# A change to a kernel

A Trainium2 kernel in raw Bass. Each change is traced through the code before it is run; then its result is given, and at the end why.

## The inputs

From the reference program:

~~~python
kernel_name = 'mk_xattn_ffn_d1_seqx_r8_f024b9'
~~~

The reference program's inputs, by name, type and shape:

~~~text
x: float32 [8, 256, 256]
ctx_512: float32 [8, 64, 64]
L0_xattn_Wq: float32 [256, 256]
L0_xattn_Wkv_expand: float32 [512, 64]
L0_xattn_Wout: float32 [256, 256]
L0_ffn_w1: float32 [1024, 256]
L0_ffn_g1: float32 [256]
L0_ffn_w2: float32 [1024, 256]
L0_ffn_g2: float32 [256]
L0_ffn_w3: float32 [256, 1024]
L0_ffn_g3: float32 [1024]
~~~

## The kernel

This version passes the check below. Parts that the changes do not touch are left out, as marked.

~~~python
import concourse.bass as bass
from concourse import mybir
from contextlib import ExitStack
fp32 = mybir.dt.float32
bf16 = mybir.dt.bfloat16
i16 = mybir.dt.int16
fp16 = mybir.dt.float16
ALU = mybir.AluOpType
ACT = mybir.ActivationFunctionType
AX = mybir.AxisListType
P = 128
ROUND = 1.5 * 2.0 ** 23
HALF_STEP = 2.0 ** -24
MASKED = -1.0e35
CLIP = 1e-4
def need(engine, semaphore, value):
    if value > 0:
        engine.wait_ge(semaphore, value)
def build_program(nc, x_d, xT_d, ctxT_d, wqT_d, wkvT_d, woutT_d, w1T_d, g1_d, w2T_d, g2_d, w3T_d, g3_d, out_d):
    B, S, D = x_d.shape
    L = ctxT_d.shape[0]
    SK = ctxT_d.shape[1] // (2 * B)
    H = w1T_d.shape[1]
    NH = 16
    HD = D // NH
    TB = S // P
    DC = D // P
    HC = H // P
    HPC = NH // DC
    PR = HPC // 2
    BD = TB * D
    NT = B * TB
    WN = H * D // P
    stack = ExitStack()
    with stack:
        def sb(name, shape, dt=fp32):
            return stack.enter_context(nc.sbuf_tensor(name, shape, dt))
        def bank(name, columns=512):
            return stack.enter_context(nc.psum_tensor(name, [P, columns], fp32))
        def sem(name):
            return stack.enter_context(nc.semaphore(name))
# ... lines 42 to 46 left out
        wkvT = sb("wkvT", [L, 2 * D])
        ctxT = sb("ctxT", [L, B, 2, SK])
        w_in = sb("w_in", [P, 3 * WN])
# ... lines 50 to 54 left out
        ones = sb("ones", [P, P])
# ... lines 56 to 63 left out
        kT = sb("kT", [P, DC, B * SK])
        v_all = sb("v_all", [P, B, D])
        k_diag = sb("k_diag", [P, 2, DC, PR, SK])
        v_pair = sb("v_pair", [P, 2, 2 * PR, 2, HD])
        neg_half = sb("neg_half", [P, TB])
        ln_bn = sb("ln_bn", [P, B, TB, 6])
        ln_mv = sb("ln_mv", [P, B, TB, 2])
        ln_ve = sb("ln_ve", [P, B, TB])
        ln_rstd = sb("ln_rstd", [P, B, TB])
# ... lines 73 to 75 left out
        probs = sb("probs", [P, TB, NH * SK])
        half_sum = sb("half_sum", [P, TB, NH, SK // 2])
        row_sum = sb("row_sum", [P, TB, NH])
        recip = sb("recip", [P, TB, NH])
# ... lines 80 to 83 left out
        abs_sum = sb("abs_sum", [P, 3])
        w_s = sb("w_s", [P, 3])
        w_tmp = sb("w_tmp", [P, 8, 3])
        w_inv = sb("w_inv", [P, 3])
# ... lines 88 to 94 stand in the diff
        fb_ve = sb("fb_ve", [P, B, TB])
        fb_a = sb("fb_a", [P, B, TB])
        fb_127a = sb("fb_127a", [P, B, TB])
        u = sb("u", [P, 2, TB, 2, D])
        u_max = sb("u_max", [P, B, TB, 2])
        um_x = sb("um_x", [P, B, TB, 2])
        m_x = sb("m_x", [P, B, TB, 2])
        rm_x = sb("rm_x", [P, B, TB, 2])
        qs_x = sb("qs_x", [P, B, TB, 2])
        dq_x = sb("dq_x", [P, B, TB, 2])
        root_x = sb("root_x", [P, B, TB, 2])
        bound_x = sb("bound_x", [P, B, TB, 2])
        q_x = sb("q_x", [P, TB, 2, D], fp16)
        xqT = sb("xqT", [P, NT, 2 * DC, P], fp16)
        gate = w_in[:, 0:2 * H].rearrange("p (t h) -> p t h", t=2)
        c_h = w_in[:, 2 * H:4 * H].rearrange("p (t h) -> p t h", t=2)
# ... lines 111 to 124 left out
        wide = bank("wide", 2048)
        bank4, bank5, bank6, bank7 = bank("bank4"), bank("bank5"), bank("bank6"), bank("bank7")
        halves = (bank6, bank7)
        down_banks = (bank4, bank7)
        GROUPS = ((0, 1), (1, 2), (2, 4), (4, 8))
        x_in = [sem(f"x_in{i}") for i in range(len(GROUPS))]
# ... lines 131 to 143 stand in the diff
        scores_done, max_ready, shifted, probs_ready, half_ready, sums_ready, recip_ready, recip_wide = map(sem, (
            "scores_done", "max_ready", "shifted", "probs_ready", "half_ready", "sums_ready", "recip_ready",
            "recip_wide"))
        sel_sum, sel_ready, rest_ready, parts_ready, maxT_done, maxT_ready = map(sem, (
            "sel_sum", "sel_ready", "rest_ready", "parts_ready", "maxT_done", "maxT_ready"))
        pT_done, pT_ready, pv_done, rT_done, rT_ready, attnT_ready, wo_done, res_done = map(sem, (
# ... lines 150 to 156 stand in the diff
            "um_scaled", "mx_ready", "rmx_ready", "qsx_ready", "dqx_ready", "rootx_ready", "boundx_ready"))
        qx_ready = sem("qx_ready")
        xqT_landed = (sem("xqT_landed_even"), sem("xqT_landed_odd"))
        up1_done, up2_done, gate_ready, hh_ready, sq_ready, c_ready, last_c_ready, cm_ready = map(sem, (
            "up1_done", "up2_done", "gate_ready", "hh_ready", "sq_ready", "c_ready", "last_c_ready", "cm_ready"))
        bound_ready, ms_ready, r_ready, rmh_ready, qsh_ready, dqh_ready = map(sem, (
            "bound_ready", "ms_ready", "r_ready", "rmh_ready", "qsh_ready", "dqh_ready"))
        qh_ready, down_done, y_ready = map(sem, ("qh_ready", "down_done", "y_ready"))
        hT_landed = (sem("hT_landed_even"), sem("hT_landed_odd"))
        stored = (sem("stored_even"), sem("stored_odd"))
        def top_half(ap):
            return ap.bitcast(bf16).rearrange("p (n two) -> p n two", two=2)[:, :, 1]
        def live(b):
            return 0 <= b < B
# ... lines 171 to 176 left out
        with nc.Block() as block:
            @block.sync
            def _(sp):
                def load_x(i):
                    first, end = GROUPS[i]
                    sp.dma_start(x_sb[:, first * BD:end * BD].rearrange("p (n d) -> p n d", d=D),
                                 x_d[first:end].rearrange("b (t p) d -> p (b t) d", p=P)).then_inc(x_in[i], 16)
                def load_xT(i):
                    first, end = GROUPS[i]
                    sp.dma_start(xT[:, :, first * S:end * S],
                                 xT_d[:, first * S:end * S].rearrange("(c p) n -> p c n", p=P)).then_inc(xT_in[i], 16)
                def load_w(i, w):
# ... lines 189 to 196 stand in the diff
                sp.dma_start(woutT[:], woutT_d.rearrange("(c p) o -> p c o", p=P)).then_inc(wout_ld, 16)
                load_xT(2)
                load_x(2)
                load_w(1, w2T_d)
                load_w(2, w3T_d)
                sp.dma_start(g12[:, 0, :], g1_d.partition_broadcast(P)).then_inc(g12_ld, 16)
                sp.dma_start(g12[:, 1, :], g2_d.partition_broadcast(P)).then_inc(g12_ld, 16)
                load_xT(3)
                load_x(3)
                sp.dma_start(g3b[:], g3_d.partition_broadcast(P)).then_inc(g3_ld, 16)
                def tokens_T(b):
                    need(sp, qx_ready, 2 * b + 2)
                    sp.dma_start_transpose(xqT[:, b * TB:(b + 1) * TB, :, :].rearrange("p t n k -> p (t n) k"),
                                           q_x[:].rearrange("p t w d -> p (t w d)")).then_inc(xqT_landed[b % 2], 16)
                def hidden_T(T, t):
                    sp.wait_ge(qh_ready, T + 1)
                    need(sp, down_done, T - 1)
                    sp.dma_start_transpose(hT[:, t, :, :], q_h[:, t, :]).then_inc(hT_landed[t], 16)
                def store(T, t):
                    sp.wait_ge(y_ready, T + 1)
# ... lines 217 to 229 left out
                for t in range(TB):
                    sp.wait_ge(stored[t], 16 * B)
            @block.gpsimd
            def _(pool):
                g = nc.gpsimd
                g.memset(ones[:], 1.0).then_inc(warm_set, 1)
# ... lines 236 to 254 left out
                g.tensor_tensor(out=head_in[:], in0=head_of[:, 0:PR], in1=head_of[:, PR:HPC],
                                op=ALU.add).then_inc(sel_in_set, 1)
                g.affine_select(out=ident_h[:], in_=ident_h[:], compare_op=ALU.is_equal, fill=0.0, base=0,
                                pattern=[[-1, P]], channel_multiplier=1).then_inc(mask_set, 1)
                g.affine_select(out=ident_s[:], in_=ident_s[:], compare_op=ALU.is_equal, fill=0.0, base=-SK,
                                pattern=[[-1, P]], channel_multiplier=1).then_inc(mask_set, 1)
                g.affine_select(out=mask_h[:], in_=mask_h[:], compare_op=ALU.is_ge, fill=MASKED, base=0,
                                pattern=[[0, HPC], [-1, SK]], channel_multiplier=1).then_inc(mask_set, 1)
                g.affine_select(out=mask_s[:], in_=mask_s[:], compare_op=ALU.is_ge, fill=MASKED, base=-SK,
                                pattern=[[0, HPC], [-1, SK]], channel_multiplier=1).then_inc(mask_set, 1)
                g.affine_select(out=key_half[:, 0:1], in_=key_half[:, 0:1], compare_op=ALU.is_ge, fill=0.0,
                                base=SK - 1, pattern=[[0, 1]], channel_multiplier=-1)
                g.affine_select(out=key_half[:, 1:2], in_=key_half[:, 1:2], compare_op=ALU.is_ge, fill=0.0,
                                base=-SK, pattern=[[0, 1]], channel_multiplier=1).then_inc(small_set, 1)
                def keys(b):
                    need(pool, scores_done, 2 * (b - 1))
                    n = 1 if b == 0 else DC
                    g.tensor_tensor(
                        out=k_diag[:, b % 2, 0:n, :, :],
                        in0=kT[:, 0:n, b * SK:(b + 1) * SK].unsqueeze(2).to_broadcast([P, n, PR, SK]),
# ... lines 275 to 291 stand in the diff
                        need(pool, probs_ready, 2 * b + t + 1)
                        e = probs[:, t, :].rearrange("p (n h k) -> p n h k", h=2, k=SK // 2)
                        last = g.tensor_tensor(out=half_sum[:, t, :, :], in0=e[:, :, 0, :], in1=e[:, :, 1, :],
                                               op=ALU.add)
                    last.then_inc(half_ready, 1)
                def factor(b):
                    need(pool, b_stats, b + 1)
                    g.tensor_scalar(fb_ve[:, b, :], fb_mv[:, b, :, 1], 1.0 + 1e-8, 1e-13, ALU.mult,
                                    ALU.add).then_inc(b_ve, 1)
                    need(pool, b_ve, b + 1)
                    g.tensor_tensor(out=fb_a[:, b, :], in0=fb_ve[:, b, :], in1=neg_half[:], op=ALU.pow).then_inc(b_a, 1)
                    need(pool, b_a, b + 1)
                    g.tensor_scalar(fb_127a[:, b, :], fb_a[:, b, :], 127 * HALF_STEP, None, ALU.mult).then_inc(b_127a, 1)
                def token_scales(b):
                    need(pool, u_max_ready, b + 1)
                    g.tensor_tensor(out=um_x[:, b, :, :], in0=u_max[:, b, :, :],
                                    in1=fb_a[:, b, :].unsqueeze(2).to_broadcast([P, TB, 2]),
                                    op=ALU.mult).then_inc(um_scaled, 1)
                    need(pool, um_scaled, b + 1)
                    g.tensor_scalar(m_x[:, b, :, :], um_x[:, b, :, :], CLIP, None, ALU.max).then_inc(mx_ready, 1)
                def token_quant_scales(b):
                    need(pool, b_127a, b + 1)
                    need(pool, rmx_ready, b + 1)
                    g.tensor_tensor(out=qs_x[:, b, :, :], in0=rm_x[:, b, :, :],
                                    in1=fb_127a[:, b, :].unsqueeze(2).to_broadcast([P, TB, 2]),
                                    op=ALU.mult).then_inc(qsx_ready, 1)
                def product_scales(b, n):
                    need(pool, mx_ready, b + n)
                    some = slice(b, b + n)
                    g.tensor_tensor(out=dq_x[:, some, :, :].rearrange("p b t w -> p (b t) w"),
                                    in0=m_x[:, some, :, :].rearrange("p b t w -> p (b t) w"),
                                    in1=w_ath[:, 0:2].unsqueeze(1).to_broadcast([P, n * TB, 2]),
# ... lines 324 to 327 left out
                                    None, ALU.mult).then_inc(rootx_ready, n)
                    g.tensor_tensor(out=bound_x[:, some, :, :].rearrange("p b t k -> p (b t) k"),
                                    in0=dq_x[:, some, :, 1:2].rearrange("p b t w -> p (b t) w").to_broadcast(
# ... lines 331 to 368 stand in the diff
                    iteration(j)
                product_scales(4, 2)
                def gained(T, t):
# ... lines 372 to 374 left out
                def scales(T, t, b):
                    now = slice(t, t + 1)
                    need(pool, sq_ready, T + 1)
                    g.tensor_scalar(ms_h[:, now], sum_sq[:, now], 1e-8, None, ALU.add).then_inc(ms_ready, 1)
                    need(pool, ms_ready, T + 1)
                    g.tensor_tensor(out=r_h[:, now], in0=ms_h[:, now], in1=neg_half[:, 0:1],
                                    op=ALU.pow).then_inc(r_ready, 1)
# ... lines 382 to 384 left out
                    g.tensor_tensor(out=bound_h[:, t, :], in0=r_h[:, now].to_broadcast([P, 2]), in1=bound_x[:, b, t, :],
                                    op=ALU.mult).then_inc(bound_ready, 1)
                pool.wait_ge(g3_ld, 16)
# ... lines 388 to 406 left out
            def _(pe):
                def transpose(out, in_, n=P):
                    return nc.tensor.matmul(out, in_, ident[0:n, 0:n], is_transpose=True, start=True, stop=True)
                def keep_warm(n):
                    for _ in range(n):
                        nc.tensor.matmul(wide[:, 512:512 + P], ones[:], ones[:], start=True, stop=True)
                def values_of(b):
                    for n in range(2):
# ... lines 415 to 420 stand in the diff
                        need(pe, qT_ready, b)
                    for kc in range(DC):
                        last = nc.tensor.matmul(bank5[:, oc * S:(oc + 1) * S], wqT[:, kc, oc * P:(oc + 1) * P],
                                                xT[:, kc, b * S:(b + 1) * S], start=(kc == 0), stop=(kc == DC - 1))
                    last.then_inc(q_done, 1)
                def scores(b):
                    need(pe, probs_ready, 2 * b)
                    for h, (to_token, mask) in enumerate(((ident_h, mask_h), (ident_s, mask_s))):
                        rows = slice(h * SK, (h + 1) * SK)
                        nc.tensor.matmul(wide[:, h * 512:(h + 1) * 512], to_token[rows, :], mask[rows, :, :],
# ... lines 431 to 435 left out
                    for t in range(TB):
                        for c in range(DC):
                            for h in range(2):
                                rows = slice(h * SK, (h + 1) * SK)
                                n = (t * 2 + h) * 512 + c * PR * SK
                                last = nc.tensor.matmul(wide[:, n:n + PR * SK], qT[rows, c, t * P:(t + 1) * P],
                                                        k_diag[rows, b % 2, c, :, :], start=(t == 1 and c == 0),
                                                        stop=True, skip_group_check=True)
                        last.then_inc(scores_done, 1)
                def maxima_T(b):
                    need(pe, parts_ready, b + 1)
                    need(pe, qT_ready, b + 1)
                    parts = max_part[:].rearrange("p i q n -> p (i q n)")
                    nc.tensor.matmul((bank5 if b else bank6)[:].bitcast(bf16)[:, 0:P], top_half(parts), ident_h[:],
                                     is_transpose=True, start=True, stop=True).then_inc(maxT_done, 1)
                def subtract_maxima(b):
                    need(pe, maxT_ready, b + 1)
                    for i in range(4):
                        rows = slice(32 * i, 32 * i + 32)
                        last = nc.tensor.matmul(wide[:, i * 512:(i + 1) * 512], maxT[rows, :], neg_sel[rows, :, :],
                                                start=False, stop=True, skip_group_check=True)
                    last.then_inc(shifted, 1)
                def recip_T(b):
                    need(pe, recip_wide, b + 1)
                    need(pe, res_done, b)
                    for c in range(DC):
                        for t in range(TB):
                            last = transpose(bank4[:, c * S + t * P:c * S + (t + 1) * P], recip_w[:, t, c * P:(c + 1) * P])
                    last.then_inc(rT_done, 1)
                def probs_T(b, t):
                    need(pe, probs_ready, 2 * b + t + 1)
                    for c in range(2):
                        need(pe, pT_ready, 4 * b + 2 * t + c - 1)
                        for i in range(PR):
                            n = c * PR + i
                            last = transpose(halves[c][:, i * P:(i + 1) * P], probs[:, t, n * P:(n + 1) * P])
                        last.then_inc(pT_done, 1)
                def weigh(b):
# ... lines 474 to 476 left out
                    for c in range(DC):
                        for r in range(PR):
                            last = nc.tensor.matmul(bank4[32 * r:32 * r + 32, c * S:(c + 1) * S],
                                                    v_pair[:, b % 2, c * PR + r, :, :], probsT[:, c * PR + r, :],
                                                    start=True, stop=True)
                    last.then_inc(pv_done, 1)
                def project(b):
                    need(pe, attnT_ready, b + 1)
                    for t in range(TB):
                        for c in range(DC):
                            last = nc.tensor.matmul(bank4[:, t * D:(t + 1) * D], attnT[:, c, t * P:(t + 1) * P],
                                                    woutT[:, c, :], start=(c == 0), stop=(c == DC - 1))
                    last.then_inc(wo_done, 1)
# ... lines 490 to 492 left out
                pe.wait_ge(wq_ld, 16)
                for kc in range(DC):
                    last = nc.tensor.matmul(wide[:, 0:D], mean_w[:], wq_in[:, kc, :], start=(kc == 0),
                                            stop=(kc == DC - 1))
                last.then_inc(mean_done, 1)
                keep_warm(4)
# ... lines 499 to 531 stand in the diff
                    maxima_T(j + 1)
                    recip_T(j)
                    subtract_maxima(j + 1)
                    if live(j + 2):
                        query(j + 2, 0)
# ... lines 537 to 548 stand in the diff
                    if w == 0:
                        need(pe, xqT_landed[T // TB % 2], 16 * (T // TB // 2 + 1))
                        need(pe, gate_ready, T)
                    else:
                        need(pe, hh_ready, T)
                    for n in range(H // 512):
                        for c in range(DC):
                            cols = w * WN + c * H + n * 512
                            last = nc.tensor.matmul(wide[:, (w * 2 + n) * 512:(w * 2 + n + 1) * 512],
                                                    xqT[:, T, w * DC + c, :], wT[:, cols:cols + 512],
                                                    start=(c == 0), stop=(c == DC - 1))
                    last.then_inc((up1_done, up2_done)[w], 1)
                def down(T, t):
                    need(pe, hT_landed[t], 16 * (T // TB + 1))
                    if T == 0:
                        need(pe, res_done, B)
                    need(pe, y_ready, T - 1)
                    w_cols = wT[:, 2 * WN:3 * WN].rearrange("p (n o) -> p n o", o=D)
                    for n in range(HC):
# ... lines 568 to 574 stand in the diff
                probs_T(7, 0)
                probs_T(7, 1)
                recip_T(7)
# ... lines 578 to 590 left out
            def _(act):
                a = nc.scalar
                def query_copy(b):
# ... lines 594 to 603 stand in the diff
                        a.copy(probsT[:, c * PR:(c + 1) * PR, t * P:(t + 1) * P],
                               halves[c][:].rearrange("p (n s) -> p n s", s=P)).then_inc(pT_ready, 1)
                def recip_widen(b):
                    need(act, recip_ready, b + 1)
                    need(act, rT_done, b)
                    a.copy(recip_w[:].rearrange("p t (n d) -> p (t n) d", d=HD),
                           recip[:].rearrange("p t n -> p (t n)").unsqueeze(2).to_broadcast(
                               [P, TB * NH, HD])).then_inc(recip_wide, 1)
                def recip_T_copy(b):
                    need(act, rT_done, b + 1)
                    a.copy(recipT[:].rearrange("p c s -> p (c s)"), bank4[:]).then_inc(rT_ready, 1)
# ... lines 615 to 621 stand in the diff
                                     scale=ln_rstd[:, b, t:t + 1]).then_inc(probs_ready, 1)
                def abs_sums(i):
                    act.wait_ge(w_ld[i], 16)
                    a.activation(wT[:, i * WN:(i + 1) * WN], w_in[:, i * WN:(i + 1) * WN], ACT.Abs,
# ... lines 626 to 633 stand in the diff
                    if b:
                        act.wait_ge(xqT_landed[(b - 1) % 2], 16 * ((b - 1) // 2 + 1))
                    for t in range(TB):
                        for w in range(2):
                            last = a.activation(q_x[:, t, w, :], u[:, b % 2, t, w, :], ACT.Identity,
                                                scale=qs_x[:, b, t, w:w + 1])
                        last.then_inc(qx_ready, 1)
# ... lines 641 to 669 stand in the diff
                for j in range(B - 1):
                    iteration(j)
                def silu(T, t, b):
                    need(act, up1_done, T + 1)
                    need(act, dqx_ready, b + 1)
                    if T == 0:
                        act.wait_ge(tanh_ready, 3)
                    need(act, hh_ready, T - 1)
                    a.activation(gate[:, t, :], wide[:, 0:H], ACT.Silu,
# ... lines 679 to 710 left out
            def _(dve):
                v = nc.vector
                def measure(b):
                    dve.wait_ge(x_in[group(b)], 16)
                    for t in range(TB):
                        v.bn_stats(ln_bn[:, b, t, :], x_tile(b, t)).then_inc(bn_done, 1)
                def aggregate(b):
                    need(dve, bn_done, 2 * b + 2)
                    for t in range(TB):
                        last = v.bn_aggr(ln_mv[:, b, t, :], ln_bn[:, b, t, :])
                    last.then_inc(stats_done, 1)
                def by_head(ap, t):
                    return ap[:].rearrange("p (t n k) -> p t n k", t=TB, k=SK)[:, t, :, :]
# ... lines 724 to 726 left out
                def maximum(b, t):
                    need(dve, scores_done, 2 * b + t + 1)
                    need(dve, maxT_done, b)
                    v.tensor_reduce(out=max_part[:, 2 * t:2 * t + 2, 0, :],
                                    in_=by_head(wide, t).rearrange("p (g n) k -> p g n k", g=2), op=ALU.max,
                                    axis=AX.X).then_inc(max_ready, 1)
                def split_maxima(b):
                    need(dve, max_ready, 2 * b + 2)
                    v.tensor_tensor(max_part[:, :, 1, :], max_part[:, :, 0, :], top_halves(0),
                                    ALU.subtract).then_inc(rest_ready, 1)
                    need(dve, rest_ready, b + 1)
                    v.tensor_tensor(max_part[:, :, 2, :], max_part[:, :, 1, :], top_halves(1),
                                    ALU.subtract).then_inc(parts_ready, 1)
                def maxima_T_copy(b):
# ... lines 741 to 748 stand in the diff
                    v.reciprocal(recip[:], row_sum[:]).then_inc(recip_ready, 1)
                def divide(b):
                    need(dve, pv_done, b + 1)
                    need(dve, rT_ready, b + 1)
                    v.tensor_tensor(attnT[:].rearrange("p c s -> p (c s)"), bank4[:],
                                    recipT[:].rearrange("p c s -> p (c s)"), ALU.mult).then_inc(attnT_ready, 1)
                def residual(b):
                    need(dve, wo_done, b + 1)
                    cols = slice(b * BD, (b + 1) * BD)
                    v.tensor_tensor(x_sb[:, cols], bank4[:], x_sb[:, cols], ALU.add).then_inc(res_done, 1)
# ... lines 759 to 762 left out
                def aggregate_sum(b):
                    need(dve, b_bn, 2 * b + 2)
                    for t in range(TB):
                        last = v.bn_aggr(fb_mv[:, b, t, :], fb_bn[:, b, t, :])
                    last.then_inc(b_stats, 1)
                def centre_gain(b):
                    need(dve, b_stats, b + 1)
                    need(dve, qx_ready, 2 * (b - 1))
                    for t in range(TB):
                        last = v.scalar_tensor_tensor(
                            out=u[:, b % 2, t, :, :], in0=x_tile(b, t).unsqueeze(1).to_broadcast([P, 2, D]),
                            scalar=fb_mv[:, b, t, 0:1], in1=g12[:], op0=ALU.subtract, op1=ALU.mult)
                    last.then_inc(u_ready, 1)
                def token_max(b):
                    need(dve, u_ready, b + 1)
                    v.tensor_reduce(out=u_max[:, b, :, :], in_=u[:, b % 2, :, :, :], op=ALU.max, axis=AX.X,
                                    apply_absolute_value=True).then_inc(u_max_ready, 1)
# ... lines 780 to 789 stand in the diff
                    instruction.then_inc(ws_step, 1)
                    dve.wait_ge(ws_step, steps[0])
                sq, poly, one_minus, log, diff, small = (w_tmp[:, n, :] for n in range(6))
                def weight_means():
                    dve.wait_ge(wsum_done, 1)
                    step(v.tensor_scalar(w_s[:], bank7[:, 0:3], 1.0 / (H * D), None, ALU.mult))
                    step(v.tensor_scalar(w_inv[:], w_s[:], 1e-8, None, ALU.add))
                    v.reciprocal(w_inv[:], w_inv[:]).then_inc(inv_ready, 1)
                def series():
                    step(v.tensor_tensor(sq, w_s[:], w_s[:], ALU.mult))
                    step(v.tensor_scalar(poly, sq, 1.0 / 13, None, ALU.mult))
                    for n in (11, 9, 7, 5, 3):
                        step(v.scalar_tensor_tensor(out=poly, in0=poly, scalar=1.0 / n, in1=sq, op0=ALU.add,
                                                    op1=ALU.mult))
                    step(v.scalar_tensor_tensor(out=poly, in0=poly, scalar=1.0, in1=w_s[:], op0=ALU.add, op1=ALU.mult))
                def log_input():
                    step(v.tensor_scalar(one_minus, w_s[:], -1.0, 1.0, ALU.mult, ALU.add))
                    step(v.reciprocal(one_minus, one_minus))
# ... lines 808 to 810 left out
                def log_branch():
                    dve.wait_ge(ln_out, 1)
                    step(v.tensor_scalar(log, w_ln[:], 0.5, None, ALU.mult))
                    step(v.tensor_tensor(diff, poly, log, ALU.subtract))
                    step(v.tensor_tensor(diff, diff, small, ALU.mult))
                    step(v.tensor_tensor(w_ath[:], log, diff, ALU.add))
                    v.tensor_scalar(w_ath[:], w_ath[:], 1.0 / 127 / HALF_STEP, None, ALU.mult).then_inc(ath_ready, 1)
                    dve.wait_ge(ath_ready, 1)
                    v.tensor_scalar(w_down[:, 1:2], w_ath[:, 2:3], 1.0, None, ALU.mult).then_inc(w_down_ready, 1)
                    v.tensor_scalar(w_down[:, 2:3], w_ath[:, 2:3], CLIP, None, ALU.mult).then_inc(w_down_ready, 1)
                dve.wait_ge(ident_set, 1)
                v.tensor_reduce(
                    out=row_sel[:], in_=ident[:].rearrange("p (i q n) -> p n i q", i=4, q=4)[:, :, :, 0:3],
                    op=ALU.add, axis=AX.XY).then_inc(sel_sum, 1)
                dve.wait_ge(mean_done, 1)
                v.scalar_tensor_tensor(
                    out=wqT[:], in0=wq_in[:], scalar=float(HD) ** -0.5,
# ... lines 828 to 864 stand in the diff
                    if j >= 1:
                        if j == 1:
                            dve.wait_ge(g12_ld, 32)
                        measure_sum(j - 1)
                        aggregate_sum(j - 1)
# ... lines 870 to 890 stand in the diff
                    need(dve, gate_ready, T + 1)
                    need(dve, up2_done, T + 1)
                    v.tensor_tensor(hh[:, t, :], gate[:, t, :], wide[:, H:2 * H], ALU.mult).then_inc(hh_ready, 1)
# ... lines 894 to 897 left out
                def hidden_max(T, t):
# ... lines 899 to 902 left out
                    v.tensor_reduce(out=c_max[:, t:t + 1], in_=c_h[:, t, :], op=ALU.max, axis=AX.X,
                                    apply_absolute_value=True).then_inc(cm_ready, 1)
                def hidden_scale(T, t):
                    one = slice(t, t + 1)
                    need(dve, cm_ready, T + 1)
                    v.reciprocal(rm_h[:, one], c_max[:, one]).then_inc(rmh_ready, 1)
# ... lines 909 to 914 left out
                def finish(T, t, b):
# ... lines 916 to 918 left out
                    v.scalar_tensor_tensor(out=y[:, t, :], in0=down_banks[t][:, 0:D], scalar=dq_h[:, T % 4:T % 4 + 1],
                                           in1=x_sb[:, T * D:(T + 1) * D], op0=ALU.mult,
                                           op1=ALU.add).then_inc(y_ready, 1)
# ... lines 922 to 956 left out
def laid_out(inputs):
    import numpy as np
    arrays = {name: np.asarray(inputs[name]) for name in _INS}
    D = arrays["x"].shape[-1]
    hd = D // 16
    rows = np.arange(D).reshape(2, 2, 4, hd).transpose(1, 0, 2, 3).reshape(D)
    wkv, ctx = arrays["L0_xattn_Wkv_expand"], arrays["ctx_512"]
# ... lines 964 to 988 left out
~~~

## The check

Each version is built for the chip and then run in the instruction-level simulator with its race detector on. The run must end, and the outputs must be finite and agree with the reference within bounds. A version can fail by a data race, a semaphore race, a deadlock, NaN or inf, wrong values, a read of memory that it has not written, or a refusal by the build. The simulator fills memory that was never written with NaN and refuses most reads of bytes that still belong to an earlier tile.

## Change 1, to the kernel above

~~~diff
--- before.py
+++ after.py
@@ -88,7 +88,7 @@
         w_ln = sb("w_ln", [P, 3])
         w_ath = sb("w_ath", [P, 3])
         w_down = sb("w_down", [P, 3])
-        w_tanh = sb("w_tanh", [P, WN])
+        w_int = sb("w_int", [P, 2, WN], i16)
         wT = sb("wT", [P, 3 * WN], bf16)
         fb_bn = sb("fb_bn", [P, B, TB, 6])
         fb_mv = sb("fb_mv", [P, B, TB, 2])
@@ -131,13 +131,13 @@
         xT_in = [sem(f"xT_in{i}") for i in range(len(GROUPS))]
         def group(b):
             return next(i for i, (first, end) in enumerate(GROUPS) if first <= b < end)
-        wq_ld, ctx_ld, wkv_ld, wout_ld, g12_ld, g3_ld = map(sem, (
-            "wq_ld", "ctx_ld", "wkv_ld", "wout_ld", "g12_ld", "g3_ld"))
+        wq_ld, ctx_ld, rest_ld, wkv_ld, wout_ld, g12_ld, g3_ld = map(sem, (
+            "wq_ld", "ctx_ld", "rest_ld", "wkv_ld", "wout_ld", "g12_ld", "g3_ld"))
         w_ld = [sem(f"w{i}_ld") for i in (1, 2, 3)]
         ones_set, warm_set, mean_set, ident_set, mask_set, sel_in_set, small_set, const_set = map(sem, (
             "ones_set", "warm_set", "mean_set", "ident_set", "mask_set", "sel_in_set", "small_set", "const_set"))
-        mean_done, wqT_set, kT_done, kT0_set, kT1_set, v_done, v_early, v_late = map(sem, (
-            "mean_done", "wqT_set", "kT_done", "kT0_set", "kT1_set", "v_done", "v_early", "v_late"))
+        mean_done, wqT_set, kT_done, kT0_set, kT1_set, kT2_set, kT3_set, v_done, v_ready = map(sem, (
+            "mean_done", "wqT_set", "kT_done", "kT0_set", "kT1_set", "kT2_set", "kT3_set", "v_done", "v_ready"))
         bn_done, stats_done, ve_done, rstd_done = map(sem, ("bn_done", "stats_done", "ve_done", "rstd_done"))
         q_done, qT_ready, kp_ready, kp0_ready, vp_ready = map(sem, (
             "q_done", "qT_ready", "kp_ready", "kp0_ready", "vp_ready"))
@@ -150,7 +150,8 @@
             "pT_done", "pT_ready", "pv_done", "rT_done", "rT_ready", "attnT_ready", "wo_done", "res_done"))
         abs_done, wsum_done, ws_step, inv_ready, ln_in, ln_out, ath_ready, w_down_ready = map(sem, (
             "abs_done", "wsum_done", "ws_step", "inv_ready", "ln_in", "ln_out", "ath_ready", "w_down_ready"))
-        tanh_ready, tern_ready = map(sem, ("tanh_ready", "tern_ready"))
+        tanh_ready = sem("tanh_ready")
+        tern_ld = [sem(f"tern{i}_ld") for i in (1, 2, 3)]
         b_bn, b_stats, b_ve, b_a, b_127a, u_ready, u_max_ready = map(sem, (
             "b_bn", "b_stats", "b_ve", "b_a", "b_127a", "u_ready", "u_max_ready"))
         um_scaled, mx_ready, rmx_ready, qsx_ready, dqx_ready, rootx_ready, boundx_ready = map(sem, (
@@ -189,8 +190,11 @@
                     sp.dma_start(w_in[:, i * WN:(i + 1) * WN].rearrange("p (c h) -> p c h", h=w.shape[1]),
                                  w.rearrange("(c p) h -> p c h", p=P)).then_inc(w_ld[i], 16)
                 sp.dma_start(wkvT[:], wkvT_d).then_inc(wkv_ld, 16)
-                sp.dma_start(ctxT[:].rearrange("l b n k -> l (b n k)"), ctxT_d).then_inc(ctx_ld, 16)
+                early = 4 * SK
+                ctx = ctxT[:].rearrange("l b n k -> l (b n k)")
+                sp.dma_start(ctx[:, 0:early], ctxT_d[:, 0:early]).then_inc(ctx_ld, 16)
                 load_x(0)
+                sp.dma_start(ctx[:, early:], ctxT_d[:, early:]).then_inc(rest_ld, 16)
                 load_xT(1)
                 load_x(1)
                 load_w(0, w1T_d)
@@ -275,17 +279,19 @@
                         in1=head_in[:].unsqueeze(1).unsqueeze(3).to_broadcast([P, n, PR, SK]),
                         op=ALU.mult).then_inc(kp_ready, 1)
                 def values(b):
+                    need(pool, v_ready, b // 2 + 1)
                     need(pool, pv_done, b - 1)
                     g.tensor_tensor(
                         out=v_pair[:, b % 2, :, :, :], in0=v_all[:, b, :].rearrange("p (n h d) -> p n h d", h=2, d=HD),
                         in1=key_half[:].unsqueeze(1).unsqueeze(3).to_broadcast([P, 2 * PR, 2, HD]),
                         op=ALU.mult).then_inc(vp_ready, 1)
-                def norm(b):
-                    need(pool, stats_done, b + 1)
-                    g.tensor_scalar(ln_ve[:, b, :], ln_mv[:, b, :, 1], 1e-5, None, ALU.add).then_inc(ve_done, 1)
-                    need(pool, ve_done, b + 1)
-                    g.tensor_tensor(out=ln_rstd[:, b, :], in0=ln_ve[:, b, :], in1=neg_half[:],
-                                    op=ALU.pow).then_inc(rstd_done, 1)
+                def norm(b, n):
+                    need(pool, stats_done, b + n)
+                    g.tensor_scalar(ln_ve[:, b:b + n, :], ln_mv[:, b:b + n, :, 1], 1e-5, None, ALU.add).then_inc(ve_done, n)
+                    need(pool, ve_done, b + n)
+                    g.tensor_tensor(out=ln_rstd[:, b:b + n, :], in0=ln_ve[:, b:b + n, :],
+                                    in1=neg_half[:].unsqueeze(1).to_broadcast([P, n, TB]),
+                                    op=ALU.pow).then_inc(rstd_done, n)
                 def half_sums(b):
                     need(pool, sums_ready, b)
                     for t in range(TB):
@@ -331,38 +337,41 @@
                                         [P, n * TB, 2]),
                                     in1=w_down[:, 0:2].unsqueeze(1).to_broadcast([P, n * TB, 2]),
                                     op=ALU.mult).then_inc(boundx_ready, n)
+                def ternary(i):
+                    need(pool, tanh_ready, i + 1)
+                    pool.dma_start(wT[:, i * WN:(i + 1) * WN], w_int[:, i % 2, :]).then_inc(tern_ld[i], 16)
                 pool.wait_ge(sel_in_set, 1)
                 pool.wait_ge(kT0_set, 1)
                 keys(0)
-                norm(0)
+                norm(0, 1)
                 pool.wait_ge(small_set, 2)
                 pool.wait_ge(kT1_set, 1)
                 keys(1)
-                pool.wait_ge(v_early, 1)
+                g.memset(w_down[:, 0:1], 127 / CLIP * HALF_STEP).then_inc(const_set, 1)
+                norm(1, 1)
                 values(0)
-                values(1)
-                g.memset(w_down[:, 0:1], 127 / CLIP * HALF_STEP).then_inc(const_set, 1)
-                norm(1)
-                half_sums(0)
                 def iteration(j):
                     if j >= 2:
                         token_quant_scales(j - 2)
+                    if j == 0:
+                        pool.wait_ge(kT2_set, 1)
+                        pool.wait_ge(kT3_set, 1)
                     if live(j + 2):
                         keys(j + 2)
+                    values(j + 1)
                     if j >= 1:
-                        if j == 1:
-                            pool.wait_ge(v_early, 2)
-                        if j == 3:
-                            pool.wait_ge(v_late, 2)
-                        values(j + 1)
                         factor(j - 1)
+                    if 2 <= j < 5:
+                        ternary(j - 2)
                     if j == B - 2:
                         pool.wait_ge(w_down_ready, 2)
                         pool.wait_ge(const_set, 1)
                         product_scales(0, 4)
                     half_sums(j + 1)
-                    if live(j + 2):
-                        norm(j + 2)
+                    if j == 0:
+                        norm(2, 2)
+                    if j == 1:
+                        norm(4, 4)
                     if j >= 1:
                         token_scales(j - 1)
                 for j in range(B - 1):
@@ -415,6 +424,9 @@
                         last = nc.tensor.matmul((bank4 if b % 4 == 0 else bank7)[:, n * D:(n + 1) * D],
                                                 ctxT[:, b + n, :, :], wkvT[:, D:2 * D], start=True, stop=True)
                     last.then_inc(v_done, 1)
+                def keys_rest(c, bank_):
+                    nc.tensor.matmul(bank_[:, 0:(B - 2) * SK], wkvT[:, c * P:(c + 1) * P],
+                                     ctxT[:, 2:B, 0, :], start=True, stop=True).then_inc(kT_done, 1)
                 def query(b, oc):
                     if oc == 0:
                         pe.wait_ge(xT_in[group(b)], 16)
@@ -499,33 +511,37 @@
                 pe.wait_ge(wkv_ld, 16)
                 pe.wait_ge(ctx_ld, 16)
                 for c in range(DC):
-                    last = nc.tensor.matmul(wide[:, (2 + c) * 512:(3 + c) * 512], wkvT[:, c * P:(c + 1) * P],
-                                            ctxT[:, :, 0, :], start=True, stop=True)
-                    last.then_inc(kT_done, 1)
+                    nc.tensor.matmul(wide[:, (2 + c) * 512:(2 + c) * 512 + 2 * SK], wkvT[:, c * P:(c + 1) * P],
+                                     ctxT[:, 0:2, 0, :], start=True, stop=True).then_inc(kT_done, 1)
                 pe.wait_ge(wqT_set, 1)
                 for oc in range(DC):
                     query(0, oc)
-                values_of(0)
+                pe.wait_ge(rest_ld, 16)
+                keys_rest(0, bank6)
                 pe.wait_ge(mask_set, 4)
                 pe.wait_ge(kT0_set, 1)
                 pe.wait_ge(kT1_set, 1)
                 scores(0)
+                query(1, 0)
+                query(1, 1)
+                keys_rest(1, bank7)
+                pe.wait_ge(sel_ready, 1)
+                pe.wait_ge(kT2_set, 1)
+                maxima_T(0)
+                values_of(0)
+                subtract_maxima(0)
+                pe.wait_ge(kT3_set, 1)
                 values_of(2)
-                query(1, 0)
-                pe.wait_ge(sel_ready, 1)
-                maxima_T(0)
-                pe.wait_ge(v_early, 1)
+                pe.wait_ge(v_ready, 1)
                 values_of(4)
-                subtract_maxima(0)
-                query(1, 1)
-                pe.wait_ge(v_early, 2)
+                pe.wait_ge(v_ready, 2)
                 values_of(6)
                 pe.wait_ge(ident_set, 1)
                 def iteration(j):
                     scores(j + 1)
                     if j == 0:
-                        pe.wait_ge(v_late, 2)
-                    if j == 2:
+                        pe.wait_ge(v_ready, 4)
+                    if j == 1:
                         pe.wait_ge(inv_ready, 1)
                     probs_T(j, 0)
                     probs_T(j, 1)
@@ -537,12 +553,12 @@
                     weigh(j)
                     if live(j + 2):
                         query(j + 2, 1)
-                    if j == 1:
-                        pe.wait_ge(abs_done, 3)
-                        nc.tensor.matmul(bank7[:, 0:3], ones[:], abs_sum[:], start=True, stop=True).then_inc(wsum_done, 1)
                     if j == 0:
                         pe.wait_ge(wout_ld, 16)
                     project(j)
+                    if j == 0:
+                        pe.wait_ge(abs_done, 3)
+                        nc.tensor.matmul(bank7[:, 0:3], ones[:], abs_sum[:], start=True, stop=True).then_inc(wsum_done, 1)
                 for j in range(B - 1):
                     iteration(j)
                 def up(T, w):
@@ -568,7 +584,8 @@
                         last = nc.tensor.matmul(down_banks[t][:, 0:D], hT[:, t, n, :], w_cols[:, n, :],
                                                 start=(n == 0), stop=(n == HC - 1))
                     last.then_inc(down_done, 1)
-                pe.wait_ge(tern_ready, 3)
+                for i in range(3):
+                    pe.wait_ge(tern_ld[i], 16)
                 need(pe, probs_ready, 2 * B)
                 up(0, 0)
                 up(0, 1)
@@ -594,10 +611,6 @@
                     need(act, q_done, DC * (b + 1))
                     need(act, scores_done, 2 * b)
                     a.copy(qT[:].rearrange("p c s -> p (c s)"), bank5[:]).then_inc(qT_ready, 1)
-                def values_copy(b):
-                    act.wait_ge(v_done, b // 2 + 1)
-                    a.copy(v_all[:, b:b + 2, :].rearrange("p b d -> p (b d)"),
-                           (bank4 if b % 4 == 0 else bank7)[:]).then_inc(v_late, 1)
                 def probs_T_copy(b, t):
                     for c in range(2):
                         need(act, pT_done, 4 * b + 2 * t + c + 1)
@@ -615,7 +628,9 @@
                 def exponentials(b):
                     need(act, shifted, b + 1)
                     need(act, rstd_done, b + 1)
-                    need(act, half_ready, b)
+                    need(act, half_ready, b - 1)
+                    if b == 1:
+                        act.wait_ge(sums_ready, 1)
                     for t in range(TB):
                         need(act, pT_done, 4 * b - 2 + 2 * t)
                         a.activation(probs[:, t, :], wide[:, t * 1024:(t + 1) * 1024], ACT.Exp,
@@ -626,8 +641,9 @@
                                  accum_out=abs_sum[:, i:i + 1]).then_inc(abs_done, 1)
                 def weight_tanh(i):
                     act.wait_ge(inv_ready, 1)
-                    need(act, tern_ready, i)
-                    a.activation(w_tanh[:], w_in[:, i * WN:(i + 1) * WN], ACT.Tanh,
+                    if i == 2:
+                        act.wait_ge(tern_ld[0], 16)
+                    a.activation(w_int[:, i % 2, :], w_in[:, i * WN:(i + 1) * WN], ACT.Tanh,
                                  scale=w_inv[:, i:i + 1]).then_inc(tanh_ready, 1)
                 def quantise(b):
                     need(act, qsx_ready, b + 1)
@@ -641,29 +657,29 @@
                 act.dma_start(wq_in[:], wqT_d.rearrange("(c p) o -> p c o", p=P)).then_inc(wq_ld, 16)
                 act.dma_start(xT[:, :, 0:S], xT_d[:, 0:S].rearrange("(c p) n -> p c n", p=P)).then_inc(xT_in[0], 16)
                 act.wait_ge(kT_done, 2)
-                a.copy(kT[:, 1, :], wide[:, 1536:2048]).then_inc(kT1_set, 1)
+                a.copy(kT[:, 1, 0:2 * SK], wide[:, 1536:1536 + 2 * SK]).then_inc(kT1_set, 1)
                 query_copy(0)
+                query_copy(1)
+                act.wait_ge(kT_done, 4)
+                a.copy(kT[:, 1, 2 * SK:B * SK], bank7[:, 0:(B - 2) * SK]).then_inc(kT3_set, 1)
+                exponentials(0)
                 abs_sums(0)
-                query_copy(1)
-                values_copy(4)
-                exponentials(0)
-                values_copy(6)
                 abs_sums(1)
                 def iteration(j):
                     recip_widen(j)
-                    if j >= 2:
-                        quantise(j - 2)
                     probs_T_copy(j, 0)
                     probs_T_copy(j, 1)
                     recip_T_copy(j)
                     exponentials(j + 1)
                     if live(j + 2):
                         query_copy(j + 2)
+                    if j >= 2:
+                        quantise(j - 2)
                     if j == 0:
                         abs_sums(2)
-                    if 2 <= j < 5:
-                        weight_tanh(j - 2)
-                    if j == 5:
+                    if 1 <= j < 4:
+                        weight_tanh(j - 1)
+                    if j == 4:
                         act.wait_ge(ln_in, 1)
                         a.activation(w_ln[:], w_ln[:], ACT.Ln).then_inc(ln_out, 1)
                         a.activation(warm_exp[:], ln_rstd[:, 0, 0:1], ACT.Exp)
@@ -741,8 +757,17 @@
                     need(dve, maxT_done, b + 1)
                     need(dve, shifted, b)
                     v.tensor_copy(maxT[:].bitcast(fp32), (bank5 if b else bank6)[:, 0:P // 2]).then_inc(maxT_ready, 1)
+                def first_sums():
+                    for t in range(TB):
+                        need(dve, probs_ready, t + 1)
+                        last = v.tensor_reduce(out=row_sum[:, t, :],
+                                               in_=probs[:, t, :].rearrange("p (n k) -> p n k", k=SK), op=ALU.add,
+                                               axis=AX.X)
+                    last.then_inc(sums_ready, 1)
+                    dve.wait_ge(sums_ready, 1)
+                    v.reciprocal(recip[:], row_sum[:]).then_inc(recip_ready, 1)
                 def sums(b):
-                    need(dve, half_ready, b + 1)
+                    need(dve, half_ready, b)
                     v.tensor_reduce(out=row_sum[:], in_=half_sum[:], op=ALU.add, axis=AX.X).then_inc(sums_ready, 1)
                     need(dve, sums_ready, b + 1)
                     need(dve, recip_wide, b)
@@ -780,10 +805,6 @@
                 def token_recip(b):
                     need(dve, mx_ready, b + 1)
                     v.reciprocal(rm_x[:, b, :, :], m_x[:, b, :, :]).then_inc(rmx_ready, 1)
-                def ternary(i):
-                    need(dve, tanh_ready, i + 1)
-                    v.tensor_scalar(wT[:, i * WN:(i + 1) * WN], w_tanh[:], ROUND, ROUND, ALU.add,
-                                    ALU.subtract).then_inc(tern_ready, 1)
                 steps = [0]
                 def step(instruction):
                     steps[0] += 1
@@ -828,37 +849,41 @@
                     in1=wide[:, 0:D].unsqueeze(1).to_broadcast([P, DC, D]), op0=ALU.mult,
                     op1=ALU.subtract).then_inc(wqT_set, 1)
                 dve.wait_ge(kT_done, 1)
-                v.tensor_copy(kT[:, 0, :], wide[:, 1024:1536]).then_inc(kT0_set, 1)
-                measure(0)
-                aggregate(0)
+                v.tensor_copy(kT[:, 0, 0:2 * SK], wide[:, 1024:1024 + 2 * SK]).then_inc(kT0_set, 1)
                 dve.wait_ge(sel_in_set, 1)
                 dve.wait_ge(kT1_set, 1)
                 v.tensor_tensor(k_diag[:, 0, 1, :, :], kT[:, 1, 0:SK].unsqueeze(1).to_broadcast([P, PR, SK]),
                                 head_in[:].unsqueeze(2).to_broadcast([P, PR, SK]), ALU.mult).then_inc(kp0_ready, 1)
+                measure(0)
+                aggregate(0)
+                dve.wait_ge(kT_done, 3)
+                v.tensor_copy(kT[:, 0, 2 * SK:B * SK], bank6[:, 0:(B - 2) * SK]).then_inc(kT2_set, 1)
                 dve.wait_ge(sel_sum, 1)
                 v.tensor_scalar(neg_sel[:], row_sel[:].unsqueeze(2).to_broadcast([P, HPC, SK]), -1.0, None,
                                 ALU.mult).then_inc(sel_ready, 1)
                 def values_copy(b):
                     dve.wait_ge(v_done, b // 2 + 1)
                     v.tensor_copy(v_all[:, b:b + 2, :].rearrange("p b d -> p (b d)"),
-                                  (bank4 if b % 4 == 0 else bank7)[:]).then_inc(v_early, 1)
-                values_copy(0)
+                                  (bank4 if b % 4 == 0 else bank7)[:]).then_inc(v_ready, 1)
                 dve.wait_ge(small_set, 1)
                 maximum(0, 0)
                 maximum(0, 1)
                 split_maxima(0)
-                values_copy(2)
                 maxima_T_copy(0)
+                values_copy(0)
                 measure(1)
                 aggregate(1)
-                sums(0)
+                values_copy(2)
+                first_sums()
+                values_copy(4)
+                values_copy(6)
                 def iteration(j):
+                    if j == 1:
+                        weight_means()
                     if j >= 2:
                         token_recip(j - 2)
                     if j >= 1:
                         residual(j - 1)
-                    if j == 6:
-                        log_branch()
                     maximum(j + 1, 0)
                     maximum(j + 1, 1)
                     split_maxima(j + 1)
@@ -870,21 +895,23 @@
                     maxima_T_copy(j + 1)
                     if j >= 1:
                         centre_gain(j - 1)
-                    if live(j + 2):
-                        measure(j + 2)
-                        aggregate(j + 2)
+                        token_max(j - 1)
+                    if j == 0:
+                        for b in range(2, 4):
+                            measure(b)
+                            aggregate(b)
                     divide(j)
-                    if 3 <= j < 6:
-                        ternary(j - 3)
-                    if j >= 1:
-                        token_max(j - 1)
-                    sums(j + 1)
-                    if j == 1:
-                        weight_means()
+                    if j == 0:
+                        for b in range(4, B):
+                            measure(b)
+                            aggregate(b)
                     if j == 2:
                         series()
                     if j == 3:
                         log_input()
+                    if j == 5:
+                        log_branch()
+                    sums(j + 1)
                 for j in range(B - 1):
                     iteration(j)
                 def gated(T, t):
~~~

### Trace

1. Hunks in order.
   - `w_tanh` fp32 `[P, WN]` becomes `w_int` i16 `[P, 2, WN]`.
   - New semaphores: `rest_ld`, `kT2_set`, `kT3_set`, `v_ready` (for `v_early`/`v_late`), and `tern_ld[3]` (for `tern_ready`).
   - SP splits the ctx load at column `4 * SK`.
   - Pool: `values` waits on `v_ready`, `norm(b, n)` is batched, `ternary` is a DMA, and the order changes with no `half_sums(0)`.
   - PE: `keys_rest` into bank6/bank7, startup reordered, bank7 weight sum moved to j=0, `inv_ready` wait moved to j=1.
   - ACT: no `values_copy`, new waits in `exponentials`, tanh into `w_int`, `quantise` later, tanh and Ln one trip earlier.
   - DVE: `first_sums`, all value copies, early `measure`, `weight_means`, `token_max` and `log_branch` moved.

2. Sizes. `bank4[:]` is 512 columns and is copied to `[P, DC, S]`, kT is copied from 512 columns of B*SK, and `reshape(2, 2, 4, hd)` fits D=256. This gives S=256, DC=2, TB=2, SK=64, B=8, PR=4, H=1024, WN=2048. `w_tanh` took 2048*4 = 8192 bytes and `w_int` takes 2*2048*2 = 8192, so space does not grow.

3. ctx split. `ctxT` is (b, n, k) with 128 columns per b, so 256 columns hold b=0,1. The first key matmuls read `ctxT[:, 0:2, 0, :]` after `ctx_ld`. `keys_rest` and `values_of(2)` onward follow `pe.wait_ge(rest_ld, 16)`. Each semaphore has one DMA. Closed.

4. kT pieces. `kT_done` rises 1, 2 (wide banks 2, 3), 3 (bank6), 4 (bank7), all from PE, whose matmuls complete in program order as the Trainium skill's TensorE page states. DVE copies columns 0:128 after 1 and 128:512 from bank6 after 3; ACT does the same after 2 and 4. `keys(0)` waits `kT0_set`, `keys(1)` also follows `kT1_set`, and `keys(2)` follows `kT2_set` and `kT3_set`. Every byte has a writer ordered before its reader.

5. Are bank6 and bank7 reused too soon? `maxima_T(0)` writes bank6 after `kT2_set`, and `values_of(2)` writes bank7 after `kT3_set`. `values_of(4)` reuses bank4 after `v_ready` 1, and `values_of(6)` reuses bank7 after `v_ready` 2. DVE copies in order 0, 2, 4, 6. PE waits `v_ready` 4 before `probs_T(0, 0)` and `recip_T(0)`. bank6 was also read by `maxima_T_copy(0)`, and `subtract_maxima(0)` waited on `maxT_ready`. No collision.

6. Does startup lock? PE runs `keys_rest(0)`, `scores(0)`, `query(1, *)`, `keys_rest(1)`, then `maxima_T(0)`.
   - `query(1, 0)` needs `qT_ready` 1 from `query_copy(0)`, which needs q_done 2: available.
   - `query_copy(1)` needs q_done 4 and scores_done 2: both earlier on PE. Then `kT_done` 4 arrives and `kT3_set` fires.
   - DVE reaches the bank6 copy after `measure(0)`; PE reached `keys_rest(0)` needing `wqT_set`, `xT_in[0]` and `rest_ld`.
   - Pool's `norm(1, 1)` needs stats_done 2, reached after `values_copy(0)`, which needs only PE's `values_of(0)`. `values(0)` then needs v_ready 1.
   - `exponentials(0)` needs rstd_done 1, which `norm(0, 1)` gave earlier. `first_sums` then gets probs_ready 2.
   No cycle.

7. Removed `half_sums(0)`. `half_ready` now equals b after `half_sums(b)`, and `sums(b)` waits for b. `exponentials(b)` overwrites `probs` of b-1 and waits `half_ready` b-1. For b=1 that is 0, so `half_ready` no longer guards the DVE read of `probs` in `first_sums`. The line `act.wait_ge(sums_ready, 1)` covers it, since the increment is on the last reduce. PE readers are covered by `pT_done` 4b-2 and 4b. For b=4, half_ready 3 is `half_sums(3)`; for b=7, 6 is `half_sums(6)`. `sums(7)` needs 7, given at pool j=6. `half_sum` itself is guarded by `sums_ready` b.

8. `first_sums` reciprocal. `row_sum` is complete at sums_ready 1, waited on before the read. Then `sums(1)` waits sums_ready 2 and recip_wide 1. The counts continue correctly.

9. `norm`. ve_done and rstd_done go 1, 2, 4, 8; the waits are `b + n` = 1, 2, 4, 8. Operands are `[P, n, TB]`, with `neg_half` broadcast on a middle dim, all SBUF and legal for Pool. stats_done 4 comes in DVE j=0 before `divide(0)`, and 8 after it. `exponentials(2)` needs rstd_done 3 in ACT j=1, supplied by pool j=0. `exponentials(4)` needs 5, supplied by pool j=1, whose stats are DVE j=0 work. The x loads have no wait on these. `measure(b)` all precede any `residual`, which writes `x_sb` in place on the same DVE.

10. `values(b)`. v_ready b//2+1 gives 1,1,2,2,3,3,4,4, which matches pairs copied. Slot b%2 reuse is guarded by pv_done b-1. In pool iteration j, `values(j + 1)` needs `weigh(j-1)`, from PE iteration j-1. Closed.

11. Weight sum at j=0. PE waits abs_done 3 after `project(0)`. ACT's `abs_sums(2)` follows `query_copy(2)`, needing q_done 6 and scores_done 4, both issued earlier in PE j=0. Is bank7 free? Its last use was `probs_T(0, 1)`, copied by ACT's `probs_T_copy(0, 1)`, which sits before `exponentials(1)` and so before `abs_sums(2)`; abs_done 3 therefore orders it. DVE's `weight_means` opens j=1, and PE waits `inv_ready` before `probs_T(1, 0)` rewrites bank7. DVE's end of j=0 waits on `half_ready` 1 and `recip_wide` 1, so no cycle.

12. Ternary path. Abs wrote scratch into `wT`; the DMA rewrites it after tanh_ready, which follows abs_done through wsum_done and inv_ready. `w_int` slot 0 is reused by i=2 after `tern_ld[0]`. Pool sends i=0 at j=2 and ACT needs it at j=3. `ternary(2)` at pool j=4 needs tanh_ready 3 from ACT j=3. PE waits every `tern_ld[i]` at 16. The int16-to-bf16 cast goes through GpSimd, which the Trainium skill's DMA page requires for casts. -1, 0 and 1 are exact in bf16.

13. Does ACT's int16 store round as the ROUND trick did? The Trainium skill does not say how ScalarE narrows to an integer. Truncation would zero nearly every weight; rounding to nearest gives the old values. The printed lines cannot settle this, so it remains a risk.

14. `quantise(j-2)` now follows `query_copy(j+2)`. DVE's `centre_gain(j-1)` needs qx_ready 2(j-2), supplied by ACT iteration j-1. That needs `token_quant_scales(j-3)` at pool j-1 and `token_recip(j-3)` at DVE j-1, fed by `token_max(j-3)` at DVE j-2. Moving `token_max` forward only shortens this. At j=6 the same spacing holds.

15. Log chain: `log_input` at DVE j=3, Ln at ACT j=4, `log_branch` at DVE j=5, and `w_down_ready` 2 waited on at pool j=6. Each is at least one trip after its source. `const_set` has its memset earlier on Pool. The order of `step` calls stays means, series, log input, branch.

16. Weighing. The riskiest new overwrite is `exponentials(1)` over `probs`, closed by `act.wait_ge(sums_ready, 1)`. bank6/bank7 reuse is closed by `kT2_set`, `kT3_set` and `v_ready`. Only the integer conversion stays unproved. The forecast is a pass, with wrong values as the residual risk.

Verdict before the run: it passes the check (chance of passing: 82 in 100).

### Result

The version passed the check. It also gave the right result on a Trainium2 chip.

## Why change 1 passed

A near version deadlocked:

~~~text
DeadlockException: Deadlock detected!
simulate(): machine quiescent with 16 timeline(s) still parked — deadlock:
  Core 0: ACT waits for PL, PL waits for ACT.
  Core 0: ACT is stuck at I-1577 (EventSemaphore, just before kernel.py:634): half_ready (Sem148) is 0 and must be >= 1. PL I-222 (TensorTensor, kernel.py:300) would add 1, but comes 1 instruction after I-220, where PL is stuck; 6 more instructions would add to it.
  Core 0: PL is stuck at I-220 (TensorTensor, kernel.py:300): probs_ready (Sem147) is 2 and must be >= 3. ACT I-1578 (Activation, kernel.py:634) would add 1, but comes 1 instruction after I-1577, where ACT is stuck; 13 more instructions would add to it.
[cut]
~~~

From that version to this one:

~~~diff
--- before.py
+++ after.py
@@ -629,5 +629,7 @@
                     need(act, shifted, b + 1)
                     need(act, rstd_done, b + 1)
-                    need(act, half_ready, b)
+                    need(act, half_ready, b - 1)
+                    if b == 1:
+                        act.wait_ge(sums_ready, 1)
                     for t in range(TB):
                         need(act, pT_done, 4 * b - 2 + 2 * t)
~~~

The change removes `half_sums(0)`, so the first `half_ready` increment comes from `half_sums(1)`, and `half_ready` equals b only after `half_sums(b)`. `exponentials(b)` overwrites `probs` of b-1, so it needs `half_ready` b-1: `need(act, half_ready, b - 1)`. For b=1 that value is 0 and `need` emits nothing, yet `first_sums` on DVE still reads `probs` of b=0. `act.wait_ge(sums_ready, 1)` orders that read, because the increment rides on the second reduce. The PE reads are covered by `pT_done` 2 and 4.

The near version kept `need(act, half_ready, b)`. At b=1 ACT waited for `half_ready` 1, with the value 0. Pool, in `half_sums(1)`, waited for `probs_ready` 3 with the value 2. The message names that cycle: the `half_ready` increment stands behind the stuck Pool instruction, and the `probs_ready` increment behind the stuck ACT wait. The deciding rule comes from the code, confirmed by the message: when a semaphore's first increment is removed and none takes its place, a wait meant for the same later increment must have its count lowered. The kernel before the change had `half_sums(0)`, which made `half_ready` 1 after b=0, so the old wait was right there.

A version with `b - 1` but no `sums_ready` wait was not run.

The trace in hindsight. The forecast was right. Step 7 decided it: it recounted `half_ready` and named the `sums_ready` wait for b=1. Step 13 left open whether the ACT write into `w_int` rounds; the simulator pass settles it for the simulator, and the right result on the chip settles it for these inputs there. The no-cycle claims of steps 6 and 11 are borne out by the run ending.

To carry over. When the first call that increments a semaphore is removed, recount each wait on it, and where the lowered count reaches 0, find which read of the buffer that wait used to guard and check that another wait covers it.
